# A change to a kernel

A Trainium2 kernel in raw Bass. Each change is traced through the code before it is run; then its result is given, and at the end why.

## The inputs

The reference program's inputs, by name, type and shape:

~~~text
x: float32 [16, 128, 256]
ctx_2048: float32 [16, 128, 256]
mask_Bx1x2048_fk1: float32 [16, 1, 256]
L0_xattn_ssm_kernel: float32 [16, 256]
L0_xattn_D: float32 [16]
L0_ffn_wa: float32 [256, 16]
L0_ffn_rg: float32 [16, 256, 128]
L0_ffn_rgb: float32 [16, 128]
L0_ffn_rw1: float32 [16, 256, 128]
L0_ffn_rb1: float32 [16, 128]
L0_ffn_rw2: float32 [16, 128, 256]
L0_ffn_rb2: float32 [16, 256]
L0_ffn_sg: float32 [2, 256, 128]
L0_ffn_sgb: float32 [2, 128]
L0_ffn_sw1: float32 [2, 256, 128]
L0_ffn_sb1: float32 [2, 128]
L0_ffn_sw2: float32 [2, 128, 256]
L0_ffn_sb2: float32 [2, 256]
L1_xattn_Wq: float32 [128, 128]
L1_xattn_bq: float32 [128]
L1_xattn_Wk: float32 [128, 128]
L1_xattn_bk: float32 [128]
L1_xattn_Wv: float32 [128, 128]
L1_xattn_bv: float32 [128]
L1_ffn_W_fc: float32 [1024, 256]
L1_ffn_W_proj: float32 [256, 1024]
~~~

## The kernel

This version passes the check below. Parts that the changes do not touch are left out, as marked.

~~~python
from contextlib import ExitStack
import concourse.bass as bass
from concourse import mybir
F32 = mybir.dt.float32
BF16 = mybir.dt.bfloat16
U32 = mybir.dt.uint32
ALU = mybir.AluOpType
ACT = mybir.ActivationFunctionType
AX_X = mybir.AxisListType.X
P = 128
B = 16
L = 256
H = 16
HD = 8
E = 16
# ... lines 16 to 23 left out
DMA = 16
NBUF = 4
PAIRS = H // 2
HR = 64
SLOTS_Q = (0, 1, 2, 0, 1, 0)
SLOTS_K = (0, 0, 0, 1, 1, 2)
NSLOT = len(SLOTS_Q)
TW = L + P
VR = 168
VB = VR - HD
# ... lines 34 to 93 left out
def past(b, n):
    return not isinstance(b, int) or b >= n
def setup(nc, sb, sem, g, a):
    kpad_dram = nc.dram_tensor("kpad_dram", (H, 512), F32, kind="Internal").ap()
    with ExitStack() as ph:
# ... lines 99 to 106 left out
        with nc.Block() as block:
# ... lines 108 to 127 left out
                nc.gpsimd.affine_select(out=g.ident[:, :], in_=g.ident[:, :], compare_op=ALU.not_equal, fill=1.0,
                                        base=0, pattern=[[-1, P]], channel_multiplier=1)
                nc.gpsimd.affine_select(out=flip[:, :], in_=flip[:, :], compare_op=ALU.not_equal, fill=1.0,
                                        base=-(P - 1), pattern=[[1, P]], channel_multiplier=1).then_inc(eye_ok, 1)
            @block.vector
            def _(dve):
                nc.vector.memset(g.epsc[:, :], EPS)
                dve.wait_ge(ker_in, 2 * DMA)
                nc.vector.tensor_tensor(kpad[:, P - 1:P], kpad[:, P - 1:P], dcol[:, :], ALU.add).then_inc(kpad_ok, 1)
                for n in range(H // 2):
                    dve.wait_ge(flipped, n + 1)
                    ps = g.bank[:, n, :].rearrange("p (h l) -> p h l", h=2)
                    nc.vector.tensor_copy(g.tmat[:, 2 * n:2 * n + 2, 0:L], ps)
                    nc.vector.tensor_copy(g.tmat[:, 2 * n:2 * n + 2, L:TW], ps[:, :, 0:P])
            @block.tensor
            def _(pe):
                pe.wait_ge(eye_ok, 1)
                pe.wait_ge(hank_in, DMA)
                for n in range(H // 2):
                    nc.tensor.matmul(g.bank[:, n, :], flip[:, :],
                                     hank[:, 2 * n:2 * n + 2, :].rearrange("p h l -> p (h l)"),
                                     start=True, stop=True).then_inc(flipped, 1)
def spill_stack(sp, parts, dram, dst, slots, spilled, stacked, turn, width=2 * L):
    for e in range(2):
        for n in range(3):
            sp.dma_start(dram[e, n].rearrange("c a l -> a c l"),
                         parts[HR * e:HR * e + HR, n, :]).then_inc(spilled, DMA)
    sp.wait_ge(spilled, turn)
    for e in range(2):
        for at, n in RUNS:
            step = slots[at + 1] - slots[at] if n > 1 else 0
            one = dram[e, slots[at]]
            src = bass.AP(one.tensor, one.offset, [[step * HD * PAIRS * width, n], [PAIRS * width, HD], [1, PAIRS * width]])
            sp.dma_start(dst(e)[HR * e + HD * at:HR * e + HD * (at + n)], src).then_inc(stacked, DMA)
RUNS = ((0, 3), (3, 2), (5, 1))
N_STACK = 2 * len(RUNS)
def convolution(nc, sb, sem, g, a):
    ctx_dram = a["ctx_2048"].rearrange("b p l -> p b l")
    q_dram = nc.dram_tensor("a_q_dram", (2, 2, 3, HD, PAIRS, 2 * L), BF16, kind="Internal").ap()
    k_dram = nc.dram_tensor("a_k_dram", (2, 2, 3, HD, PAIRS, 2 * L), BF16, kind="Internal").ap()
    with ExitStack() as ph:
        ctx_sb = sb(ph, "a_ctx", [P, 2, 2 * L])
        xn = sb(ph, "a_xn", [P, 2, 2 * L])
        rest = sb(ph, "a_rest", [P, 2, 2, 2 * L])
        qpart = sb(ph, "a_qpart", [P, 2, 3, 2 * L], BF16)
        kpart = sb(ph, "a_kpart", [P, 2, 3, 2 * L], BF16)
        qs = sb(ph, "a_qs", [P, 2, PAIRS, 2 * L], BF16)
        kz = sb(ph, "a_kz", [P, 2, 2, PAIRS, 2 * L], BF16)
        vz = sb(ph, "a_vz", [P, 2, 2, KB, 4 * VR])
        pm = sb(ph, "a_pm", [P, PM, 2, TW])
        stats_ok, root_ok, rstd_ok = sem("a_stats_ok"), sem("a_root_ok"), sem("a_rstd_ok")
        ctx_in = [sem(f"a_ctx_in{n}") for n in range(2)]
        xn_ok = sem("a_xn_ok")
        high_ok, rest_ok, mid_ok, parts_ok = sem("a_high_ok"), sem("a_rest_ok"), sem("a_mid_ok"), sem("a_parts_ok")
        zeroed = sem("a_zeroed")
        spilled = [sem(f"a_spilled{n}") for n in range(4)]
        stacked = [sem(f"a_stacked{n}") for n in range(2)]
        turned, vz_ok = sem("a_turned"), sem("a_vz_ok")
        scored, masked, gathered, added = sem("a_scored"), sem("a_masked"), sem("a_gathered"), sem("a_added")
        NU = PAIRS
        NQ = NU // 2
        STEPS = B // 2
        with nc.Block() as block:
            @block.sync
            def _(sp):
                def place(i, w):
                    j = 2 * i + w
                    sp.wait_ge(zeroed, 2)
                    sp.wait_ge(parts_ok, j + 1)
                    spill_stack(sp, qpart[:, w], q_dram[w], lambda e: qs[:, w], SLOTS_Q, spilled[w], stacked[w], 6 * DMA * (i + 1))
                    spill_stack(sp, kpart[:, w], k_dram[w], lambda e: kz[:, w, e], SLOTS_K, spilled[2 + w], stacked[w], 6 * DMA * (i + 1))
                place(0, 0)
                place(0, 1)
                with sp.Fori(1, STEPS // 2) as i:
                    place(i, 0)
                    place(i, 1)
            @block.gpsimd
            def _(pool):
                def load(i, w):
                    j = 2 * i + w
                    if past(j, 2):
                        pool.wait_ge(turned, j - 1)
                        pool.wait_ge(parts_ok, j - 1)
                    pool.dma_start(ctx_sb[:, w, :].rearrange("p (b l) -> p b l", b=2),
                                   ctx_dram[:, bass.ds(2 * j, 2), :]).then_inc(ctx_in[w], DMA)
                def split(i, w):
                    j = 2 * i + w
                    pool.wait_ge(high_ok, 2 * (j + 1))
                    nc.gpsimd.tensor_tensor(rest[:, w, 0, :], xn[:, w, :], qpart[:, w, 0, :], ALU.subtract).then_inc(rest_ok, 1)
                    nc.gpsimd.tensor_tensor(rest[:, w, 1, :], ctx_sb[:, w, :], kpart[:, w, 0, :], ALU.subtract).then_inc(rest_ok, 1)
                    pool.wait_ge(mid_ok, 2 * (j + 1))
                    if past(j, 2):
                        pool.wait_ge(scored, 2 * NU * (j - 1))
                    nc.gpsimd.tensor_tensor(qpart[:, w, 2, :], rest[:, w, 0, :], qpart[:, w, 1, :], ALU.subtract)
                    nc.gpsimd.tensor_tensor(kpart[:, w, 2, :], rest[:, w, 1, :], kpart[:, w, 1, :], ALU.subtract).then_inc(parts_ok, 1)
                load(0, 0)
                load(0, 1)
                nc.gpsimd.memset(qs[:, :, :, :].rearrange("p n a l -> p (n a l)").bitcast(U32), 0)
                nc.gpsimd.memset(kz[:, :, :, :, :].rearrange("p n a e l -> p (n a e l)").bitcast(U32), 0).then_inc(zeroed, 1)
# ... lines 227 to 239 left out
            def _(act):
                row_root(nc, act, g, stats_ok, root_ok)
                def prep(i, w):
# ... lines 243 to 245 left out
                    if past(j, 2):
                        act.wait_ge(spilled[w], 6 * DMA * i)
                        act.wait_ge(spilled[2 + w], 6 * DMA * i)
                    nc.scalar.copy(qpart[:, w, 0, :], xn[:, w, :]).then_inc(high_ok, 1)
                    nc.scalar.copy(kpart[:, w, 0, :], ctx_sb[:, w, :]).then_inc(high_ok, 1)
                    act.wait_ge(rest_ok, 2 * (j + 1))
                    nc.scalar.copy(qpart[:, w, 1, :], rest[:, w, 0, :]).then_inc(mid_ok, 1)
                    nc.scalar.copy(kpart[:, w, 1, :], rest[:, w, 1, :]).then_inc(mid_ok, 1)
                    act.wait_ge(zeroed, 2)
                    act.wait_ge(turned, j + 1)
                    if past(j, 2):
                        act.wait_ge(gathered, 2 * NQ * (j - 1))
                    for v in range(2):
                        for k in range(KB):
                            n = KB * v + k
                            src = g.bank[:, 7, P * n:P * n + P].rearrange("p (q r c) -> p r q c", r=4, c=HD)
                            dst = vz[:, w, v, k, :].rearrange("p (r w) -> p r w", w=VR)[:, :, 0:P].rearrange(
                                "p r (q c) -> p r q c", c=32)[:, :, :, 0:HD]
                            cp = nc.scalar.copy(dst, src)
# ... lines 265 to 271 left out
            def _(dve):
                row_stats(nc, dve, g, stats_ok)
                row_rstd(nc, dve, g, root_ok, rstd_ok)
                def norm(i, w):
                    j = 2 * i + w
                    if past(j, 2):
# ... lines 278 to 282 left out
                def masks(i, w, v):
                    b = 2 * (2 * i + w) + v
                    for n in range(NU):
                        dve.wait_ge(scored, NU * b + n + 1)
                        if past(b, 1) or n >= PM:
# ... lines 288 to 308 left out
            def _(pe):
                def turn(i, w):
                    j = 2 * i + w
                    pe.wait_ge(ctx_in[w], DMA * (i + 1))
                    if past(j, 1):
                        pe.wait_ge(vz_ok, j)
                    for n in range(2 * KB):
                        t = nc.tensor.transpose(g.bank[:, 7, P * n:P * n + P], ctx_sb[:, w, P * n:P * n + P], g.ident[:, :])
                    t.then_inc(turned, 1)
                def scores(i, w, v, n):
                    b = 2 * (2 * i + w) + v
                    if n == 0 and v == 0:
                        pe.wait_ge(stacked[w], 2 * N_STACK * DMA * (i + 1))
                    if past(b, 1) or n >= 3:
                        pe.wait_ge(masked, NU * b + (n - 2 if n >= 3 else 0))
                    s, pair = 2 * (n % 3), UNIT_PAIR[n]
                    for e in range(2):
                        keys, queries = kz[:, w, e, pair, L * v:L * v + L], qs[:, w, pair, L * v:L * v + L]
# ... lines 327 to 329 left out
                def values(i, w, v, r):
                    b = 2 * (2 * i + w) + v
                    pe.wait_ge(masked, NU * b + 2 * r + 2)
                    if r == 0:
                        pe.wait_ge(vz_ok, 2 * i + w + 1)
                        if past(b, 1):
                            pe.wait_ge(added, b)
                    for k in (0, 1) if r == 0 else (1, 0):
                        for q in range(4):
                            n, e = 2 * r + q % 2, q // 2
                            probs = pm[:, n % PM, e, :]
                            vals = vz[:, w, v, k, VB * r + 32 * q:VB * r + 32 * q + 32]
                            o = g.bank[32 * q:32 * q + 32, 6, :]
                            if k == 0:
                                mm = nc.tensor.matmul(o[:, 0:L], vals, probs[:, 0:L], start=(r == 0), stop=(r == 3),
                                                      tile_position=(0, 32 * q))
                            else:
                                mm = nc.tensor.matmul(o[:, P:L], vals, probs[:, L:TW], start=False, stop=False,
                                                      skip_group_check=True, tile_position=(0, 32 * q))
                    mm.then_inc(gathered, 1)
                def batch(i, w, v):
                    for n in range(NU):
                        scores(i, w, v, n)
                        if n >= 3 and n % 2:
                            values(i, w, v, (n - 3) // 2)
                    values(i, w, v, 3)
                def steps(i, last=False):
                    turn(i, 1)
                    batch(i, 0, 0)
                    batch(i, 0, 1)
                    if not last:
                        turn(i + 1, 0)
                    batch(i, 1, 0)
                    batch(i, 1, 1)
                turn(0, 0)
# ... lines 365 to 369 left out
def route(nc, sb, sem, g, a):
    xnt = g.xnt
    with ExitStack() as ph:
# ... lines 373 to 384 left out
        part = sb(ph, "r_part", [P, 2, B, E], BF16)
# ... lines 386 to 391 left out
        with nc.Block() as block:
# ... lines 393 to 420 left out
            def _(act):
                row_root(nc, act, g, stats_ok, root_ok)
                def copies(i, u):
                    b = 2 * i + u
                    act.wait_ge(turned, b + 1)
                    if past(b, 2):
# ... lines 427 to 445 left out
            def _(dve):
                row_stats(nc, dve, g, stats_ok)
                row_rstd(nc, dve, g, root_ok, rstd_ok)
                def norm(i, u):
                    b = 2 * i + u
                    if past(b, 2):
# ... lines 452 to 497 left out
                then(nc.vector.tensor_copy(part[:, 0, :, :], c))
                then(nc.vector.tensor_copy(cw[:, :, 0:E], part[:, 0, :, :]))
                then(nc.vector.tensor_tensor(pick[:, 0, :, :], c, cw[:, :, 0:E], ALU.subtract))
                then(nc.vector.tensor_copy(part[:, 1, :, :], pick[:, 0, :, :]))
                then(nc.vector.tensor_copy(cw[:, :, 32:32 + E], part[:, 1, :, :]))
# ... lines 503 to 507 left out
            def _(pe):
                def turn(i, u):
                    b = 2 * i + u
                    pe.wait_ge(xn_ok, b + 1)
                    if past(b, 2):
                        pe.wait_ge(xt_ok, b - 1)
                    for k in range(KB):
                        t = nc.tensor.transpose(g.bank[:, u, P * k:P * k + P], xn[:, u, P * k:P * k + P], g.ident[:, :])
                    t.then_inc(turned, 1)
                def logits(i, u):
                    b = 2 * i + u
                    pe.wait_ge(xt_ok, b + 1)
                    if past(b, 2):
# ... lines 521 to 524 left out
                def turns(i, last=False):
                    turn(i, 1)
                    logits(i, 0)
                    if not last:
                        turn(i + 1, 0)
                    logits(i, 1)
                pe.wait_ge(wa_in, DMA)
                turn(0, 0)
# ... lines 533 to 547 left out
def experts(nc, sb, sem, g, a):
# ... lines 549 to 551 left out
    with ExitStack() as ph:
# ... lines 553 to 556 left out
        gated, upped, gl_ok, hid_ok, y_ok, spread, used, summed, added, held = (sem("m_" + n) for n in
            ("gated", "upped", "gl_ok", "hid_ok", "y_ok", "spread", "used", "summed", "added", "held"))
        RING, YR = 2, 3
        with nc.Block() as block:
# ... lines 561 to 576 left out
            def _(dve):
# ... lines 578 to 580 left out
                def hidden(i, e):
# ... lines 582 to 586 left out
                    dst = hid[:, e % 2, :] if e < E else y[:, e % YR, :]
                    ins = nc.vector.scalar_tensor_tensor(out=dst, in0=g.bank[:, 2 + e % 2, :], scalar=g.bcol[:, 1, e:e + 1],
                                                         in1=gl[:, e % RING, :], op0=ALU.add, op1=ALU.mult)
                    ins.then_inc(hid_ok, 1)
                def weigh(i, e):
                    n = NE * i + e
                    dve.wait_ge(hid_ok, n + 1 + RING)
                    dve.wait_ge(spread, E * i + e + 1)
# ... lines 595 to 610 left out
            def _(pe):
# ... lines 612 to 614 left out
                def first(i, e):
# ... lines 616 to 626 left out
                    if e < E:
                        pe.wait_ge(y_ok, E * i + e + 1)
                        nc.tensor.matmul(g.bank[:, 4 + e % 2, :], g.select[0:CT, e, :], g.cparts[0:CT, bass.ds(i * NT, NT)],
                                         start=True, stop=True).then_inc(spread, 1)
# ... lines 631 to 641 left out
                    mm.then_inc(used, 1)
                with pe.Fori(0, B // TG) as i:
                    first(i, 0)
                    for e in range(NE):
                        if e + 1 < NE:
                            first(i, e + 1)
                        second(i, e)
                    pe.wait_ge(held, i + 1)
                    for t in range(TG):
                        mm = nc.tensor.matmul(g.bank[:, 6 + t // 2, L * (t % 2):L * (t % 2) + L], cstat[CT:CT + NE, P * t:P * t + P],
                                              g.b2[CT:CT + NE, :], start=False, stop=True, skip_group_check=True)
                    mm.then_inc(summed, 1)
N_WEIGHTS = 4 * 3 + 3 + 2
def attention(nc, sb, sem, g, a):
    SCALE = 1.0 / float(HD) ** 0.5
    NU, NQ = PAIRS, PAIRS // 2
    AUG = 3 + NSLOT
    AT = HD * NSLOT
    S0, X0, V0 = 16, 2, 2
    ctx_dram = a["ctx_2048"]
    mask_dram = a["mask_Bx1x2048_fk1"]
    q_dram = nc.dram_tensor("c_q_dram", (2, 2, 3, HD, PAIRS, L), BF16, kind="Internal").ap()
    k_dram = nc.dram_tensor("c_k_dram", (2, 2, 3, HD, PAIRS, L), BF16, kind="Internal").ap()
    aug_dram = nc.dram_tensor("c_aug_dram", (B, 2, AUG, L), BF16, kind="Internal").ap()
    max_dram = nc.dram_tensor("c_max_dram", (2, 3, 2, PAIRS, L), BF16, kind="Internal").ap()
    with ExitStack() as ph:
        ctx_sb = sb(ph, "c_ctx", [P, 4, L])
        xn = sb(ph, "c_xn", [P, 2, L])
        qk = sb(ph, "c_qk", [P, 2, 2, L])
        rest = sb(ph, "c_rest", [P, 2, 2, L])
        part = sb(ph, "c_part", [P, 2, 2, 3, L], BF16)
        qs = sb(ph, "c_qs", [P, 4, PAIRS, L], BF16)
        kz = sb(ph, "c_kz", [P, 4, 2, PAIRS, L], BF16)
        vz = sb(ph, "c_vz", [P, 4, KB, 4 * VR])
        ones = sb(ph, "c_ones", [P, 4, 32])
        probs = sb(ph, "c_probs", [P, PM, 2, KB * L])
        mask_all = sb(ph, "c_mask_all", [P, B, L])
        mask_col = sb(ph, "c_mask_col", [P, KB, B])
        mrow = sb(ph, "c_mrow", [B, L])
        mwork = sb(ph, "c_mwork", [B, 2, L])
        mpart = sb(ph, "c_mpart", [B, 2, 3, L], BF16)
        aug = sb(ph, "c_aug", [B, 2, AUG, L], BF16)
        w_in = sb(ph, "c_w_in", [P, 3, P])
        wt = sb(ph, "c_wt", [P, 3, P])
# ... lines 686 to 695 left out
        names = ("xn_ok", "proj", "qk_ok", "high_ok", "rest_ok", "mid_ok", "parts_ok", "v_done", "vz_ok",
                 "maxed", "reduced", "chain", "turned", "nm_ok", "scored", "probed", "gathered", "rec_ok", "taken", "o_ok",
                 "added", "zeroed", "stats_ok", "root_ok", "rstd_ok", "w_turned", "w_ok", "b_ok", "mchain", "const_ok")
        (xn_ok, proj, qk_ok, high_ok, rest_ok, mid_ok, parts_ok, v_done, vz_ok, maxed, reduced, chain, turned, nm_ok,
# ... lines 700 to 703 left out
        spilled = [[sem(f"c_spilled{t}{n}") for n in range(2)] for t in "qk"]
        stacked = [sem(f"c_stacked{n}") for n in range(4)]
# ... lines 706 to 708 left out
        def after(i, u, d):
            return i + (u + d) // 4, (u + d) % 4
# ... lines 711 to 716 left out
                body(B // 4 - 1, u)
        def ahead(i, u, d):
            return not isinstance(i, int) or 4 * i + u + d < B
        with nc.Block() as block:
            @block.sync
            def _(sp):
                sp.dma_start(mrow[:, :], mask_dram.rearrange("b o l -> b (o l)")).then_inc(mrow_in, DMA)
                for n, w in enumerate("qkv"):
                    sp.dma_start(w_in[:, n, :], a["L1_xattn_W" + w]).then_inc(weights_in, DMA)
                for n, w in enumerate("qk"):
                    sp.dma_start(bias[:, n:n + 1], a["L1_xattn_b" + w].rearrange("(c o) -> c o", o=1)).then_inc(weights_in, DMA)
                sp.dma_start(bv[:, :], a["L1_xattn_bv"].rearrange("(o c) -> o c", o=1)).then_inc(weights_in, DMA)
                m = mask_dram
                sp.dma_start(mask_all[:, :, :], bass.AP(m.tensor, 0, [[0, P], [L, B], [1, L]])).then_inc(mask_in, DMA)
                sp.wait_ge(mchain, 2 + 5 + 2 * NSLOT)
                sp.dma_start(aug_dram, aug[:, :, :, :]).then_inc(aug_out, DMA)
                def place(i, u):
                    b = 4 * i + u
                    sp.wait_ge(zeroed, 2)
                    sp.wait_ge(parts_ok, b + 1)
                    t = 2 * i + u // 2 + 1
                    spill_stack(sp, part[:, u % 2, 0], q_dram[u % 2], lambda e: qs[:, u], SLOTS_Q, spilled[0][u % 2], stacked[u],
                                6 * DMA * t, L)
                    spill_stack(sp, part[:, u % 2, 1], k_dram[u % 2], lambda e: kz[:, u, e], SLOTS_K, spilled[1][u % 2], stacked[u],
                                6 * DMA * t, L)
                def max_rows(i, u):
                    b = 4 * i + u
                    sp.wait_ge(nm_ok, b + 1)
                    sp.dma_start(max_dram[u % 2].rearrange("n e a l -> (n e a) l"), nm[:, u, :]).then_inc(max_out[u % 2], DMA)
                    sp.wait_ge(max_out[u % 2], DMA * (2 * i + u // 2 + 1))
                    for e in range(2):
                        sp.dma_start(qs[HR * e + AT:HR * e + AT + 3, u], max_dram[u % 2, :, e]).then_inc(max_in[u], DMA)
# ... lines 749 to 762 stand in the diff
                def load(i, u):
                    pool.dma_start(ctx_sb[:, u, :], ctx_dram[4 * i + u]).then_inc(ctx_in[u], DMA)
                def split(i, u):
                    b = 4 * i + u
                    w = u % 2
                    pool.wait_ge(high_ok, 2 * (b + 1))
                    for t in range(2):
                        nc.gpsimd.tensor_tensor(rest[:, w, t, :], qk[:, w, t, :], part[:, w, t, 0, :], ALU.subtract).then_inc(rest_ok, 1)
                    pool.wait_ge(mid_ok, 2 * (b + 1))
                    pool.wait_ge(rest_ok, 2 * (b + 1))
                    if past(b, 4) or not isinstance(i, int):
                        pool.wait_ge(scored, NU * (b - 3) + S0)
                    for t in range(2):
                        ins = nc.gpsimd.tensor_tensor(part[:, w, t, 2, :], rest[:, w, t, :], part[:, w, t, 1, :], ALU.subtract)
                    ins.then_inc(parts_ok, 1)
                    if isinstance(b, int) and b == 0:
                        pool.wait_ge(aug_out, DMA)
                        pool.wait_ge(zeroed, 2)
                    for e in range(2):
                        for t, rows in enumerate((qs[:, u], kz[:, u, e])):
                            tab = aug_dram[b, t]
                            src = bass.AP(tab.tensor, tab.offset, [[L, AUG], [0, PAIRS], [1, L]])
# ... lines 785 to 791 left out
                def before():
# ... lines 793 to 798 left out
                    for r in range(4):
                        nc.gpsimd.memset(ones[:, r, HD * r:HD * r + HD], 1.0).then_inc(const_ok, 1)
                    nc.gpsimd.tensor_copy(identb[:, :], g.ident[:, :]).then_inc(const_ok, 1)
                    nc.gpsimd.memset(qs[:, :, :, :].rearrange("p n a l -> p (n a l)").bitcast(U32), 0)
                    nc.gpsimd.memset(kz[:, :, :, :, :].rearrange("p n e a l -> p (n e a l)").bitcast(U32), 0).then_inc(zeroed, 1)
# ... lines 804 to 807 left out
                def body(i, u):
                    if ahead(i, u, 3):
                        split(*after(i, u, 3))
                    if ahead(i, u, 4):
                        pool.wait_ge(v_done, 4 * i + u + 1)
                        load(*after(i, u, 4))
# ... lines 814 to 816 left out
            def _(act):
                def high(i, u):
                    b = 4 * i + u
                    act.wait_ge(qk_ok, 2 * (b + 1))
                    if past(b, 2):
                        for t in range(2):
                            act.wait_ge(spilled[t][u % 2], 6 * DMA * (2 * i + u // 2))
                    for t in range(2):
                        nc.scalar.copy(part[:, u % 2, t, 0, :], qk[:, u % 2, t, :]).then_inc(high_ok, 1)
                def middle(i, u):
                    act.wait_ge(rest_ok, 2 * (4 * i + u + 1))
                    for t in range(2):
                        nc.scalar.copy(part[:, u % 2, t, 1, :], rest[:, u % 2, t, :]).then_inc(mid_ok, 1)
                def spread(i, u):
                    b = 4 * i + u
                    act.wait_ge(v_done, b + 1)
                    for k in range(KB):
                        src = g.bank[:, 7, P * k:P * k + P].rearrange("p (q r c) -> p r q c", r=4, c=HD)
                        dst = vz[:, u, k, :].rearrange("p (r w) -> p r w", w=VR)[:, :, 0:P].rearrange(
                            "p r (q c) -> p r q c", c=32)[:, :, :, 0:HD]
                        cp = nc.scalar.activation(dst, src, ACT.Identity, scale=mask_col[:, k, bass.ds(b, 1)])
                    cp.then_inc(vz_ok, 1)
                def maxima(i, u):
                    b = 4 * i + u
                    act.wait_ge(turned, b + 1)
                    nc.scalar.copy(nm[:, u, :], g.bank[0:3 * H, 7, 0:P].bitcast(BF16)).then_inc(nm_ok, 1)
                def probabilities(i, u, n):
                    b = 4 * i + u
                    act.wait_ge(scored, NU * b + n + 1 + S0)
                    act.wait_ge(gathered, NQ * b + n // 2 - 1 + V0)
                    s = 2 * (n % 2)
                    nc.scalar.activation(probs[:, n % PM, :, :], g.bank[:, s:s + 2, :], ACT.Exp).then_inc(probed, 1)
                def before():
                    act.sem_inc(probed, X0)
                    row_root(nc, act, g, stats_ok, root_ok)
                    act.wait_ge(w_turned, 1)
                    nc.scalar.mul(wt[:, 0, :], g.bank[:, 0, 0:P], SCALE)
                    nc.scalar.copy(wt[:, 1:3, :], g.bank[:, 0, P:3 * P].rearrange("p (n c) -> p n c", n=2))
                    nc.scalar.copy(mask_col[:, :, :], g.bank[:, 1, 0:KB * B].rearrange("p (k b) -> p k b", k=KB)).then_inc(w_ok, 1)
                    act.wait_ge(weights_in, 6 * DMA)
# ... lines 857 to 882 stand in the diff
                def norm(i, u):
                    b = 4 * i + u
                    if past(b, 2):
                        dve.wait_ge(proj, b - 1)
                    nc.vector.tensor_scalar(xn[:, u % 2, :], g.x_all[:, b, :], g.mv[:, b, 0:1], g.rstd[:, b, :],
                                            ALU.subtract, ALU.mult).then_inc(xn_ok, 1)
                def project(i, u):
                    b = 4 * i + u
                    dve.wait_ge(proj, b + 1)
                    if past(b, 2):
                        dve.wait_ge(rest_ok, 2 * (b - 1))
                    for t in range(2):
                        nc.vector.scalar_tensor_tensor(out=qk[:, u % 2, t, :], in0=g.bank[:, 7, L * t:L * t + L],
                                                       scalar=bias[:, t:t + 1], in1=mask_all[:, b, :],
                                                       op0=ALU.add, op1=ALU.mult).then_inc(qk_ok, 1)
                def reduce(i, u, n):
                    b = 4 * i + u
                    dve.wait_ge(maxed, NU * b + n + 1)
                    dst = mx[:, u % 2, :, :].rearrange("p k (e a) -> p a e k", e=2)[:, n, :, :]
                    nc.vector.tensor_reduce(dst, g.bank[:, 4:6, :].rearrange("p e (k l) -> p e k l", k=KB), AX_X,
                                            ALU.max).then_inc(reduced, 1)
                def negate(i, u):
                    b = 4 * i + u
                    dve.wait_ge(reduced, NU * (b + 1))
# ... lines 907 to 916 left out
                def take(i, u):
                    b = 4 * i + u
                    dve.wait_ge(gathered, NQ * (b + 1) + V0)
                    if past(b, 2):
                        dve.wait_ge(added, b + 1)
                    nc.vector.reciprocal(rec[:, u % 2, :], g.bank[:, 6, L:2 * L]).then_inc(rec_ok, 1)
                    dve.wait_ge(rec_ok, b + 1)
                    nc.vector.tensor_tensor(o[:, u % 2, :], g.bank[:, 6, 0:L], rec[:, u % 2, :], ALU.mult).then_inc(taken, 1)
                def before():
# ... lines 926 to 933 left out
                    for n in range(3):
                        then(nc.vector.tensor_copy(mpart[:, :, n, :], mwork[:, :, :]))
                        if n < 2:
                            then(nc.vector.tensor_tensor(mwork[:, :, :], mwork[:, :, :], mpart[:, :, n, :], ALU.subtract))
                    nc.vector.memset(aug[:, 0, 0:3, :], 0.0)
                    nc.vector.memset(aug[:, 1, 0:3, :], 1.0)
                    for t, slots in enumerate((SLOTS_Q, SLOTS_K)):
                        for n, slot in enumerate(slots):
                            then(nc.vector.tensor_copy(aug[:, t, 3 + n, :], mpart[:, t, slot, :]))
                    row_stats(nc, dve, g, stats_ok)
                    row_rstd(nc, dve, g, root_ok, rstd_ok)
                    dve.sem_inc(scored, S0)
                    dve.sem_inc(taken, 1)
                    nc.vector.memset(mpt[:, :, :, :].rearrange("p k n h -> p (k n h)").bitcast(U32), 0).then_inc(chain, 1)
                    norm(0, 0)
                    norm(0, 1)
                    dve.wait_ge(b_ok, 1)
                    dve.wait_ge(mask_in, DMA)
# ... lines 952 to 961 stand in the diff
                    norm(0, 3)
                    project(0, 3)
                def body(i, u):
                    for n in range(NU):
                        if ahead(i, u, 2):
                            reduce(*after(i, u, 2), n)
                    if ahead(i, u, 2):
# ... lines 969 to 976 stand in the diff
                def project(i, u):
                    b = 4 * i + u
                    pe.wait_ge(xn_ok, b + 1)
# ... lines 980 to 987 stand in the diff
                def values(i, u):
                    b = 4 * i + u
                    pe.wait_ge(qk_ok, 2 * (b + 1))
                    for k in range(KB):
                        ps = g.bank[:, 7, P * k:P * k + P]
                        nc.tensor.matmul(ps, ctx_sb[:, u, P * k:P * k + P], wt[:, 2, :], start=True, stop=False)
                        mm = nc.tensor.matmul(ps, one_row[:, :], bv[:, :], start=False, stop=True)
                    mm.then_inc(v_done, 1)
                def maxima(i, u, n):
                    b = 4 * i + u
                    if n == 0:
                        pe.wait_ge(stacked[u], 2 * N_STACK * DMA * (i + 1))
                        pe.wait_ge(aug_in[u], 4 * DMA * (i + 1))
                    if past(b, 1) or n:
                        pe.wait_ge(reduced, NU * b + n)
                    for e in range(2):
                        for k in range(KB):
                            mm = nc.tensor.matmul(g.bank[:, 4 + e, L * k:L * k + L], qs[:, u, n, P * k:P * k + P], kz[:, u, e, n, :],
                                                  start=True, stop=True)
                    mm.then_inc(maxed, 1)
                def turn(i, u, last):
                    b = 4 * i + u
                    pe.wait_ge(chain, 4 * (b + 1) + 1)
                    pe.wait_ge(vz_ok, last)
                    for k in range(KB):
                        t = nc.tensor.transpose(g.bank[:, 7, 64 * k:64 * k + 64].bitcast(BF16),
                                                mpt[:, k, :, :].rearrange("p n h -> p (n h)"), identb[:, :])
                    t.then_inc(turned, 1)
                def scores(i, u, n):
# ... lines 1017 to 1019 left out
                    pe.wait_ge(probed, NU * b + n + 1)
                    s, pair = 2 * (n % 2), UNIT_PAIR[n]
                    for e in range(2):
                        for k in range(KB):
                            mm = nc.tensor.matmul(g.bank[:, s + e, L * k:L * k + L], kz[:, u, e, pair, P * k:P * k + P], qs[:, u, pair, :],
                                                  start=True, stop=True)
                    mm.then_inc(scored, 1)
                def gather(i, u, r):
                    b = 4 * i + u
                    pe.wait_ge(probed, NU * b + 2 * r + 2 + X0)
                    if r == 0:
                        pe.wait_ge(taken, b + 1)
                    for k in range(KB):
                        for t in range(2):
                            for q in range(4):
                                n, e = 2 * r + q % 2, q // 2
                                lhs = ones[:, r, :] if t else vz[:, u, k, VB * r + 32 * q:VB * r + 32 * q + 32]
                                mm = nc.tensor.matmul(g.bank[32 * q:32 * q + 32, 6, L * t:L * t + L], lhs,
                                                      probs[:, n % PM, e, L * k:L * k + L],
                                                      start=(r == 0 and k == 0 and t == 0), stop=(r == 3 and k == 1),
                                                      skip_group_check=True, tile_position=(0, 32 * q))
                    mm.then_inc(gathered, 1)
                def before():
                    pe.sem_inc(gathered, V0)
                    pe.wait_ge(weights_in, 6 * DMA)
                    for n in range(3):
                        t = nc.tensor.transpose(g.bank[:, 0, P * n:P * n + P], w_in[:, n, :], g.ident[:, :])
                    pe.wait_ge(mrow_in, DMA)
                    for k in range(KB):
                        t = nc.tensor.transpose(g.bank[:, 1, B * k:B * k + B], mrow[:, P * k:P * k + P], g.ident[0:B, 0:B])
# ... lines 1050 to 1066 stand in the diff
                    b = 4 * i + u
# ... lines 1068 to 1081 stand in the diff
                    scores(i, u, 5)
                    m(5)
                    scores(i, u, 6)
                    m(6)
                    gather(i, u, 2)
                    scores(i, u, 7)
# ... lines 1088 to 1095 stand in the diff
                run(pe, before, body)
def ternary(nc, sb, sem, g, a):
    N = HB * L
    NG = N // GROUP
    with ExitStack() as ph:
        w = sb(ph, "t_w", [P, 2, N])
        wb = sb(ph, "t_wb", [P, 2, N], BF16)
        mag = sb(ph, "t_mag", [P, 2, N], BF16)
        sign = sb(ph, "t_sign", [P, 2, N], BF16)
        tern = sb(ph, "t_tern", [P, 2, N], BF16)
        total = sb(ph, "t_total", [P, 2, NG])
        scale = sb(ph, "t_scale", [P, 2, NG], BF16)
        limit = sb(ph, "t_limit", [P, 2, NG])
        identb = sb(ph, "t_identb", [P, P], BF16)
        w_in, rounded, signed, chain, id_ok, turned, copied = (sem("t_" + n) for n in
            ("w_in", "rounded", "signed", "chain", "id_ok", "turned", "copied"))
        with nc.Block() as block:
            @block.sync
            def _(sp):
# ... lines 1115 to 1132 left out
            def _(dve):
# ... lines 1134 to 1140 left out
                def spread(t):
                    return t[:, :, :].rearrange("p m (n o) -> p (m n) o", o=1).broadcast_to([P, 2 * NG, GROUP])
# ... lines 1143 to 1147 left out
                then(nc.vector.tensor_tensor(by_group(tern), by_group(mag), spread(limit), ALU.is_gt))
                then(nc.vector.tensor_tensor(by_group(tern), by_group(tern), spread(scale), ALU.mult))
# ... lines 1150 to 1289 left out
def kernel(**inputs):
# ... lines 1291 to 1296 left out
    for name in _INS:
        x = _np.ascontiguousarray(inputs[name])
        arrays[f"in_{name}"] = x
        args[name] = nc.dram_tensor(f"in_{name}", x.shape, _mybir.dt.from_np(x.dtype), kind="ExternalInput").ap()
    out = nc.dram_tensor("out_0", (B, P, L), _mybir.dt.float32, kind="ExternalOutput").ap()
# ... lines 1302 to 1304 left out
~~~

## The check

Each version is built for the chip and then run in the instruction-level simulator with its race detector on. The run must end, and the outputs must be finite and agree with the reference within bounds. A version can fail by a data race, a semaphore race, a deadlock, NaN or inf, wrong values, a read of memory that it has not written, or a refusal by the build. The simulator fills memory that was never written with NaN and refuses most reads of bytes that still belong to an earlier tile.

## Change 1, to the kernel above

~~~diff
--- before.py
+++ after.py
@@ -749,14 +749,13 @@
                 def before():
                     place(0, 0)
                     place(0, 1)
+                    place(0, 2)
                     max_rows(0, 0)
-                    place(0, 2)
-                    max_rows(0, 1)
                 def body(i, u):
+                    if ahead(i, u, 1):
+                        max_rows(*after(i, u, 1))
                     if ahead(i, u, 3):
                         place(*after(i, u, 3))
-                    if ahead(i, u, 2):
-                        max_rows(*after(i, u, 2))
                 run(sp, before, body)
             @block.gpsimd
             def _(pool):
@@ -857,26 +856,24 @@
                     nc.scalar.mul(bias[:, 0:1], bias[:, 0:1], SCALE).then_inc(b_ok, 1)
                     act.wait_ge(mask_in, DMA)
                     act.wait_ge(zeroed, 2)
-                    for u in range(2):
+                    for u in range(3):
                         high(0, u)
                         middle(0, u)
                         spread(0, u)
                     maxima(0, 0)
-                    high(0, 2)
-                    middle(0, 2)
-                    spread(0, 2)
-                    maxima(0, 1)
                 def body(i, u):
-                    for n in range(NU):
+                    if ahead(i, u, 3):
+                        high(*after(i, u, 3))
+                    probabilities(i, u, 0)
+                    if ahead(i, u, 3):
+                        middle(*after(i, u, 3))
+                    probabilities(i, u, 1)
+                    if ahead(i, u, 3):
+                        spread(*after(i, u, 3))
+                    if ahead(i, u, 1):
+                        maxima(*after(i, u, 1))
+                    for n in range(2, NU):
                         probabilities(i, u, n)
-                        if n == 0 and ahead(i, u, 3):
-                            high(*after(i, u, 3))
-                        if n == 1 and ahead(i, u, 3):
-                            middle(*after(i, u, 3))
-                        if n == 4 and ahead(i, u, 3):
-                            spread(*after(i, u, 3))
-                        if n == 6 and ahead(i, u, 2):
-                            maxima(*after(i, u, 2))
                 run(act, before, body)
             @block.vector
             def _(dve):
@@ -952,10 +949,10 @@
                     project(0, 0)
                     project(0, 1)
                     norm(0, 2)
+                    project(0, 2)
                     for n in range(NU):
                         reduce(0, 0, n)
                     negate(0, 0)
-                    project(0, 2)
                     for n in range(NU):
                         reduce(0, 1, n)
                     negate(0, 1)
@@ -969,8 +966,9 @@
                         negate(*after(i, u, 2))
                     if ahead(i, u, 4):
                         norm(*after(i, u, 4))
+                    take(i, u)
+                    if ahead(i, u, 4):
                         project(*after(i, u, 4))
-                    take(i, u)
                 run(dve, before, body)
             @block.tensor
             def _(pe):
@@ -980,8 +978,8 @@
                     pe.wait_ge(ctx_in[u], DMA * (i + 1))
                     if past(b, 1):
                         pe.wait_ge(vz_ok, b)
-                    if past(b, 2):
-                        pe.wait_ge(nm_ok, b - 1)
+                    if past(b, 3):
+                        pe.wait_ge(nm_ok, b - 2)
                     for t, src in enumerate((xn[:, u % 2, :], ctx_sb[:, u, :])):
                         mm = nc.tensor.matmul(g.bank[:, 7, L * t:L * t + L], wt[:, t, :], src, start=True, stop=True)
                     mm.then_inc(proj, 1)
@@ -1050,17 +1048,14 @@
                     t.then_inc(w_turned, 1)
                     pe.wait_ge(w_ok, 1)
                     pe.wait_ge(const_ok, 7)
-                    for u in range(2):
+                    for u in range(3):
                         project(0, u)
                         values(0, u)
                     for n in range(NU):
                         maxima(0, 0, n)
-                    turn(0, 0, 2)
-                    project(0, 2)
-                    values(0, 2)
+                    turn(0, 0, 3)
                     for n in range(NU):
                         maxima(0, 1, n)
-                    turn(0, 1, 3)
                     project(0, 3)
                     scores(0, 0, 0)
                 def body(i, u):
@@ -1068,14 +1063,16 @@
                     m = (lambda n: maxima(*after(i, u, 2), n)) if ahead(i, u, 2) else (lambda n: None)
                     m(0)
                     scores(i, u, 1)
+                    if ahead(i, u, 3):
+                        values(*after(i, u, 3))
                     m(1)
+                    if ahead(i, u, 1):
+                        turn(*after(i, u, 1), b + 4 if ahead(i, u, 3) else B)
                     scores(i, u, 2)
                     m(2)
                     gather(i, u, 0)
                     scores(i, u, 3)
                     m(3)
-                    if ahead(i, u, 3):
-                        values(*after(i, u, 3))
                     scores(i, u, 4)
                     m(4)
                     gather(i, u, 1)
@@ -1088,8 +1085,6 @@
                     m(7)
                     if ahead(i, u, 1):
                         scores(*after(i, u, 1), 0)
-                    if ahead(i, u, 2):
-                        turn(*after(i, u, 2), b + 4 if ahead(i, u, 3) else B)
                     gather(i, u, 3)
                     if ahead(i, u, 4):
                         project(*after(i, u, 4))
~~~

### Trace

1. The diff, hunk by hunk, with b = 4i+u.
 - SP: place(2) moves ahead of max_rows(0). The body becomes max_rows(b+1), place(b+3). It touches q_dram, k_dram, max_dram, qs, kz, spilled, stacked, nm_ok and max_in.
 - ACT: the prologue does high/middle/spread for 0..2, then maxima(0). In the body spread(b+3) and maxima(b+1) follow probabilities(b,1). It touches part, vz, nm and bank 7.
 - DVE: project(2) precedes reduce(0,0). In the body take(b) precedes project(b+4). It touches qk, o and bank 7.
 - PE project: the nm_ok wait becomes b-2 from b=3 on.
 - PE order: project/values 0..2, turn(0) with last=3, turn(1) leaves the prologue. In the body values(b+3) and then turn(b+1) stand near scores(b,1).

2. Bank 7 in the prologue. project(2) waits `vz_ok` >= 2, so spread(1) has read the bank. values(2) waits qk_ok >= 6, so DVE has read project(2). turn(0) waits vz_ok >= 3, after spread(2). project(3) waits vz_ok >= 3 and nm_ok >= 1, which is the copy of turn(0). All readers are covered.

3. Bank 7 in the body. At b=0, values(3) waits qk_ok >= 8, turn(1) waits vz_ok >= 4, and project(4) waits vz_ok >= 4 and nm_ok >= 2. At b=5, turn(6) waits vz_ok >= 9 and project(9) waits nm_ok >= 7, which counts maxima(6). The altered constant matches the later turn.

4. Bank 7 at the end. At b=13 and b=14 no project stands between turn(14) and turn(15). Is the read by maxima(14) over before turn(15)? scores(14,0) stands between them on PE, but its first wait lines are left out, so this edge cannot be read. The old tail had the same neighbours on PE, scores(14,0) before turn(15), so the change likely adds no new exposure here. Before turn(14), scores(13,0) stands after turn(13) likewise.

5. Is there a cycle in the body? Take b=0. ACT high(3) needs qk_ok 8, given by DVE project(3) at the end of its prologue. Middle(3) needs split(3), which needs high_ok. PE scores(0,1) needs probed >= 2, and X0 = 2 meets it. values(3) needs qk_ok 8. Spread(3) then gets v_done 4, turn(1) gets vz_ok 4 and chain from negate(1), and maxima(1) gets turned 2. PE scores(0,2) needs probed 3, from probabilities(0,0), issued earlier. max_rows(1) runs on SP before place(3), so scores(1,0) at the end of PE body(0) can be fed. No cycle shows. Trip 5 has the same shape. At b=15 every ahead() is false, leaving scores, probabilities, gathers and take on PE, ACT and DVE.

6. DVE: take(b) waits on gather(b,3), which PE issues before project(b+4). norm(b+4), which PE project(b+4) needs, comes before take. That closes without a cycle. In the prologue project(2) waits proj >= 3 and rest_ok >= 2; PE project(2) needs xn_ok 3 from norm(2), one line above, and vz_ok 2 from ACT.

7. vz slot reuse: spread(b+3) writes vz[(b+3)%4], read by gather(b-1,3). probabilities(b,1) waits gathered >= 4b-1+V0, a real count of 4b-1, which omits gather(b-1,3). The remaining wait is `act.wait_ge(v_done, b + 1)`, which here is b+4. values(b+3) follows gather(b-1,3) on PE, and the Trainium skill's TensorE page states that matmuls start and complete in program order. So v_done covers the gather.

8. mpt: the lines of negate after its `reduced` wait are left out. turn(b+1) precedes m(7) of b+2 on PE, and reduce(b+2,7) waits maxed, so negate(b+2) is after turn(b+1). For negate(1), turn(0) precedes maxima(0,1) on PE. Ordered.

9. max_dram[u%2]: max_rows(b+1) rewrites the slot of b-1. Its nm_ok needs turn(b+1), after the scores of b-1. That the scores wait on max_in lies in left-out lines; the relation is no weaker than a whole batch of slack. The max rows of qs[u] are written after turn(b+1), hence after every maxima matmul of that batch read them.

10. q_dram and k_dram have two slots, indexed u%2. spill_stack writes `dram[e, n]`, waits only `spilled`, then issues the DRAM reads that increment `stacked`. It never waits on stacked. What orders place(b)'s spill after place(b-2)'s stacking reads? In the old order, place(2) came after max_rows(0): `sp.wait_ge(nm_ok, b + 1)` with 1 came from maxima(0), from turn(0), from chain and reduced, from PE maxima(0,0,0), which had waited `stacked[u]` >= 2*N_STACK*DMA = 192. That was the edge.

11. New body: place(b+3) follows max_rows(b+1), whose nm_ok >= b+2 implies stacked for b+1, the batch using the same slot. At b=0 place(3) follows max_rows(1), and at b=12 place(15) follows max_rows(13). Those are ordered.

12. New prologue: place(0), place(1), place(2), max_rows(0). place(2) writes q_dram[0] and k_dram[0]. Its waits are zeroed >= 2 and parts_ok >= 3. parts_ok 3 comes from split(2), which waits high_ok 6, mid_ok 6 and rest_ok 6; its scored wait is skipped at b=2. high(2) waits qk_ok 6 and spilled[t][0] >= 96, i.e. the spill writes of batch 0, not its stacking reads. qk_ok 6 comes from DVE project(2), from PE project(2), which waits vz_ok 2, ctx_in and xn_ok. PE waits on stacked[0] only at maxima(0,0,0), now after values(2). The printed chain holds no stacked wait.

13. Could the common SP queue supply the order? The Trainium skill's DMA page says nothing orders DMAs across the 16 engines; finished reading is guaranteed only within one queue of one engine, and the ordering an author has is the completion semaphore. The stacking reads and the spills have different outer dimensions (such as [3, 8] against [8, 8]), and no line ties each byte to one engine. So stacking DMAs of batch 0 may still be reading q_dram[0] while the spills of batch 2 overwrite it.

14. Could an unseen line close it? Part of split's table DMA and of the pool prologue is left out; no printed line there concerns stacked. part itself is safe: high(2) waits spilled.

15. Weighing: no deadlock appears and bank 7 stays ordered. The fault met first is the write-after-read on DRAM slot 0 in the prologue, between stacking of batch 0 and spilling of batch 2. In timing the reads would probably be over, so values would likely be right, but nothing orders the accesses and a race detector should report it. The forecast is a data race. The remaining doubt is whether the detector credits same-queue order.

Verdict before the run: it fails with a data race (chance of passing: 17 in 100).

### Result

The version failed with a data race.

~~~text
RaceCondition: Single-core race (core 0)
WRITE(c_q_dram) without proper synchronization with prior op READ(c_q_dram) that updates c_stacked0 to 32, but this WRITE only waited on c_stacked0 >= 0. Both are SDMA packets (numbered per (queue, engine) ring, over the whole run, in the order their producers registered them): prior is packets on HWDGE queue of SP (qSPDynamicHW) engines 0,1,2,3,4,5,6,7,8,9,10,11,12,13,14,15 (#238 on engine 0); current is packets on HWDGE queue of SP (qSPDynamicHW) engines 0,1,2,3,4,5,6,7 (#280 on engine 0): the two DMAs spray these bytes over their engines differently (or the simulator does not know which eng [cut]
Prior Instruction I-3331 :  SP DMACopy out=[dt.bfloat16@c_qs_set+196608:[[8192, 16], [1, 2048]]] in=[dt.bfloat16@c_q_dram_set:[[2048, 16], [1, 2048]]] queue=qSPDynamicHW mode=Copy oob_is_err=True cce_op=AluOpType.bypass single_packet=False ant_dge_precooked=True  update:S[c_stacked0]+=16
Current Instruction I-3380 :  SP DMACopy out=[dt.bfloat16@c_q_dram_set+16384:[[256, 8], [2048, 8], [1, 256]]] in=[dt.bfloat16@c_part_set+256:[[3072, 64], [1, 1], [1, 256]]] queue=qSPDynamicHW mode=Copy oob_is_err=True cce_op=AluOpType.bypass single_packet=False ant_dge_precooked=False  update:S[c_spilledq0]+=16
~~~

## Trying a fix

Step 12 found this. The message's READ is a batch 0 stacking DMA, reaching `c_stacked0` = 32; its WRITE is a `place(0, 2)` spill with `c_stacked0 >= 0`. Twelve stackings owe 2*6*16 = 192. SP must wait for that between them. Its tail is cut.

~~~diff
--- before.py
+++ after.py
@@ -750,4 +750,5 @@
                     place(0, 0)
                     place(0, 1)
+                    sp.wait_ge(stacked[0], 2 * N_STACK * DMA)
                     place(0, 2)
                     max_rows(0, 0)
~~~

All twelve batch 0 stackings are issued before the wait, so 192 is reachable without another engine, and every spill of batch 2 follows it in both DRAM tensors. The next increments of `stacked[0]` come later on SP. In the body, `max_rows` of b+1 already orders `place` of b+3. The remaining risk is a hidden second fault: the shorter `gathered` cover of `vz`, or an edge resting on left-out lines of `scores` or `negate`. Chance of passing: 86 in 100.

The patched version passed the check.

The run confirms that the wait for `stacked[0]` cures the fault and that the rest of the change passes with it; the patched version was not run on a chip. The count of 192 recounts correctly. The patch gives up one overlap: batch 2's spills can no longer be issued while batch 0's stackings are in flight. `max_rows(0, 0)` could not be issued then in any case, since its `nm_ok` comes after PE's wait on `stacked[0]`. The reordering stays whole.

## Why change 1 failed

The deciding rule is the Trainium skill's DMA page: nothing orders DMAs across the 16 engines except a completion semaphore. Before the change several paths led back to PE's wait on `stacked[0]`. On SP, `max_rows(0, 0)` stood ahead of `place(0, 2)`. The others reached it through `parts_ok`: PE's `project(0, 2)` stood behind `maxima(0, 0, n)` and waited for `nm_ok` >= 1, DVE's `project(0, 2)` stood behind `reduce(0, 0, n)`, and ACT's `high(0, 2)` stood behind `maxima(0, 0)`. The change cut all of them. A chip could therefore feed batch 2's parts into batch 0 (not run).

The trace in hindsight. The forecast was right. Step 12 decided it: the wait chain of `place(0, 2)` holds no `stacked` wait. Step 10 had found one lost edge, and its 2*6*16 = 192 is the count that the patched version waits for. Its "That was the edge" is false as a claim of the only one: in the old order `parts_ok` >= 3 also came after PE's `stacked[0]` wait, because `project(0, 2)` followed `maxima(0, 0, n)`. Moving `max_rows(0, 0)` alone would have left that path. The first result settles step 15's doubt over the shared SP queue: the checker gives these two DMAs no order, because they spread the bytes over their engines differently or, by the words before the cut, because it does not know the engines. It also settles step 14's question about unseen lines, since no `stacked0` wait stood before the write. Step 15's timing remark is a guess that no run tests. Step 4 is false in saying that its edge cannot be read. The line `pe.wait_ge(probed, NU * b + n + 1)` of `scores` is printed: for `scores(14, 0)` it asks for 113, which less X0 = 2 is 111 and counts `probabilities(13, 6)`. ACT runs that after `maxima(14)`, so the read is over before `turn(15)`. Steps 8 and 9 leaned on left-out lines; the patched version passes with them as they are, but the reasoning in those steps is not tested line by line. The `k_dram` reuse is not named by the message; in the patched version the one wait covers it too, since `stacked[0]` counts the stackings of both tensors.

To carry over. When work on any engine is reordered around a reused DRAM scratch slot, check that the next write to the slot still waits, directly or through a chain, on the completion semaphore of the DMAs that read it, the prologue trips included. Without such a wait, the write is ordered after the read where both are known to run, in that order, on the same queue of the same DMA engine.
